# A change to a kernel

A Trainium2 kernel in Tile. Each change is traced through the code before it is run; then its result is given, and at the end why.

## The inputs

From the reference program:

~~~python
kernel_name = 'mk_conv_seq_d4_conv_nhwc64_59bde8'
~~~

The reference program's inputs, by name, type and shape:

~~~text
x: float32 [4, 64, 64, 64]
L0_conv_Wq: float32 [64, 64]
L0_conv_bq: float32 [64]
L0_conv_Wk: float32 [64, 64]
L0_conv_bk: float32 [64]
L0_conv_Wv: float32 [64, 64]
L0_conv_bv: float32 [64]
L0_conv_gamma: float32 [1]
L1_conv_w_theta: float32 [64, 8]
L1_conv_w_phi: float32 [64, 8]
L1_conv_w_g: float32 [64, 32]
L1_conv_w_o: float32 [32, 64]
L1_conv_b_o: float32 [64]
L1_conv_u_theta: float32 [8]
L1_conv_u_phi: float32 [8]
L1_conv_u_g: float32 [32]
L1_conv_u_o: float32 [64]
L1_conv_sigma: float32 []
L2_conv_gn_w: float32 [64]
L2_conv_gn_b: float32 [64]
L2_conv_Wq: float32 [64, 64]
L2_conv_bq: float32 [64]
L2_conv_Wk: float32 [64, 64]
L2_conv_bk: float32 [64]
L2_conv_Wv: float32 [64, 64]
L2_conv_bv: float32 [64]
L2_conv_Wp: float32 [64, 64]
L2_conv_bp: float32 [64]
L3_conv_gamma: float32 [64]
L3_conv_beta: float32 [64]
L3_conv_wq: float32 [64, 64]
L3_conv_bq: float32 [64]
L3_conv_wk: float32 [64, 64]
L3_conv_bk: float32 [64]
L3_conv_wv: float32 [64, 64]
L3_conv_bv: float32 [64]
L3_conv_wp: float32 [64, 64]
L3_conv_bp: float32 [64]
~~~

## The kernel

This version passes the check below. Parts that the changes do not touch are left out, as marked.

~~~python
from contextlib import ExitStack
import concourse.bass as bass
import concourse.tile as tile
from concourse import mybir
from concourse.bass import ds
from concourse.masks import make_identity
FP = mybir.dt.float32
I32 = mybir.dt.int32
AF = mybir.ActivationFunctionType
ALU = mybir.AluOpType
AX = mybir.AxisListType
PSUM = bass.MemoryType.PSUM
SUM_MIN, SUM_MAX = 1e-25, 1e30
def general_path(tc: tile.TileContext, a: dict, out: bass.AP):
    ctx = ExitStack()
    with ctx:
        nc = tc.nc
        x = a["x"]
        B, H, W, C = x.shape
        N = H * W
        P = 128
        NB = N // P
        CH = 1024
        NCH = N // CH
        const = ctx.enter_context(tc.tile_pool(name="const", bufs=1))
        small = ctx.enter_context(tc.tile_pool(name="small", bufs=4))
        xin_p = ctx.enter_context(tc.tile_pool(name="xin", bufs=2))
        xa_p = ctx.enter_context(tc.tile_pool(name="xa", bufs=2))
        qk_p = ctx.enter_context(tc.tile_pool(name="qk", bufs=1))
        v_p = ctx.enter_context(tc.tile_pool(name="v", bufs=2))
        p_p = ctx.enter_context(tc.tile_pool(name="p", bufs=9))
        pt_p = ctx.enter_context(tc.tile_pool(name="pt", bufs=3))
        o_p = ctx.enter_context(tc.tile_pool(name="o", bufs=2))
        ps_s = ctx.enter_context(tc.tile_pool(name="ps_s", bufs=2, space=PSUM))
        ps_t = ctx.enter_context(tc.tile_pool(name="ps_t", bufs=2, space=PSUM))
        ps_o = ctx.enter_context(tc.tile_pool(name="ps_o", bufs=2, space=PSUM))
        def s_tile():
            return ps_s.tile([P, CH], FP, tag="s", name="s")
        def t_tile():
            return ps_t.tile([P, 512], FP, tag="t", name="t")
        def o_tile():
            return ps_o.tile([P, 512], FP, tag="o", name="o")
        def load_x(b):
            t = xin_p.tile([P, NB, C], FP, tag="xin", name="xin")
            half = NB // 2
            src = x[b].rearrange("h w c -> (h w) c").rearrange("(t p) c -> p t c", p=P)
            nc.sync.dma_start(t[:, :half, :], src[:, :half, :])
            nc.sync.dma_start(t[:, half:, :], src[:, half:, :])
            return t
        xin = load_x(0)
        def ctile(shape, name):
            return const.tile(shape, FP, tag=name, name=name)
        def column(dst, src):
            nc.scalar.dma_start(dst, src.rearrange("(c o) -> c o", o=1))
        def rows(dst, src):
            nc.scalar.dma_start(dst, src.partition_broadcast(dst.shape[0]))
# ... lines 57 to 70 left out
        def twice(name, src):
            t = ctile([C, 2, C], name)
            for i in range(2):
                nc.scalar.dma_start(t[:, i, :], src)
            return t.rearrange("p i f -> p (i f)")
        def column_twice(name, src):
            t = ctile([P, 1], name)
            for i in range(2):
                column(t[i * C : (i + 1) * C, :], src)
            return t
# ... lines 81 to 132 left out
            def col(name):
                return ctile([r, 1], f"{name}_{n}")
            def inverse_norm(dst, squares):
                nc.scalar.activation(dst, squares, AF.Sqrt)
                nc.vector.tensor_scalar(dst, dst, 1e-12, None, ALU.add)
                nc.vector.reciprocal(dst, dst)
# ... lines 139 to 171 left out
        def scores(dst, q, blk, k, c, kk, step):
            for i in range(2):
                r = slice(i * step, i * step + kk)
                nc.tensor.matmul(
                    dst[:, ds(i * 512, 512)],
                    q[r, ds(blk * P, P)],
                    k[r, ds(c * CH + i * 512, 512)],
                    start=True, stop=True,
                )
        def project(dst, w, rhs, m, evacuate):
            for c in range(NCH):
                s = s_tile()
                for i in range(2):
                    nc.tensor.matmul(
                        s[:m, ds(i * 512, 512)], w, rhs[:, ds(c * CH + i * 512, 512)],
                        start=True, stop=True,
                    )
                evacuate(c, dst, s)
        def biased(bias):
            def evacuate(c, dst, s):
                if c % 2 == 0:
                    nc.vector.tensor_scalar(dst[:, ds(c * CH, CH)], s, bias, None, ALU.add)
                else:
                    nc.scalar.activation(dst[:, ds(c * CH, CH)], s, AF.Identity, bias=bias)
            return evacuate
        def values(v, w, bias, rhs):
            for g in range(NB // 8):
                t = t_tile().rearrange("p (i f) -> p i f", f=C)
                for i in range(8):
                    nc.tensor.matmul(t[:, i, :], rhs[:, ds((g * 8 + i) * P, P)], w, start=True, stop=True)
                nc.vector.tensor_tensor(
                    v[:, g * 8 : g * 8 + 8, 0:C], t, bias.unsqueeze(1).to_broadcast([P, 8, C]), ALU.add
                )
        def attention(q, k, v, kk, step, nch, d, group, finish):
# ... lines 206 to 209 left out
            def stage_s(u):
                blk, c = divmod(u, nch)
                if c == 0:
                    nms[blk] = small.tile([P, nch], FP, tag=f"nm{nch}", name="nm")
                s = s_tile()
                scores(s, q, blk, k, c, kk, step)
                return s
            def stage_exp(u, s):
                blk, c = divmod(u, nch)
                nm = nms[blk]
                nc.vector.tensor_reduce(nm[:, c : c + 1], s, AX.X, ALU.max, negate=True)
                p = p_p.tile([P, CH], FP, tag="p", name="p")
                nc.scalar.activation(p, s, AF.Exp, bias=nm[:, c : c + 1])
                return p
            def stage_t(u, p):
                pt = pt_p.tile([P, 8, P], FP, tag="pt", name="pt")
                for h in range(2):
                    t = t_tile().rearrange("p (i f) -> p i f", f=P)
                    for i in range(4):
                        nc.tensor.transpose(t[:, i, :], p[:, ds((4 * h + i) * P, P)], ident)
                    if h == 0:
                        nc.vector.tensor_copy(pt[:, 0:4, :], t)
                    else:
                        nc.scalar.copy(pt[:, 4:8, :], t)
                return pt
# ... lines 235 to 248 left out
            def combine(blk, o):
# ... lines 250 to 252 left out
                if i == 0:
                    on[g] = o_p.tile([P, group, d], FP, tag=f"on{d}", name="on")
                if nch == 1:
                    total = o[:, 0, :]
                else:
                    least = small.tile([P, 1], FP, tag="least", name="least")
                    nc.vector.tensor_reduce(least, nm, AX.X, ALU.min)
                    wgt = small.tile([P, nch], FP, tag="wgt", name="wgt")
                    nc.scalar.activation(wgt, nm, AF.Exp, bias=least, scale=-1.0)
                    ow = small.tile([P, nch, d], FP, tag="ow", name="ow")
# ... lines 263 to 265 left out
                    total = small.tile([P, d], FP, tag="total", name="total")
                    nc.vector.tensor_reduce(total, ow.rearrange("p c f -> p f c"), AX.X, ALU.add)
                rz = small.tile([P, 1], FP, tag="rz", name="rz")
# ... lines 269 to 282 left out
        def transposed(o, d, name):
            t = t_tile()
            for i in range(4):
                nc.tensor.transpose(t[:d, ds(i * P, P)], o[:, i, :], ident)
            oT = o_p.tile([d, 512], FP, tag=name, name=name)
            nc.scalar.copy(oT, t[:d, :])
            return oT
        def big(name):
            return qk_p.tile([P, N], FP, tag=name, name=name)
        def xa(name):
            return xa_p.tile([C, N], FP, tag="xa", name=name)
        def layer0(xin):
# ... lines 295 to 303 left out
            v = v_p.tile([P, NB, C + 1], FP, tag="v", name="v0")
            values(v, wv0, bv0, xT)
            acc = [o_tile(), o_tile(), t_tile(), t_tile()]
            LAG = 6
            ps, vs, nms, zs = {}, {}, {}, {}
            for u in range(NB * NCH + LAG):
                if u < NB * NCH:
                    i, c = divmod(u, NCH)
                    if c == 0:
                        nms[i] = small.tile([P, NCH], FP, tag="nm0", name="nm0")
                        zs[i] = small.tile([P, NCH], FP, tag="z0", name="z0")
# ... lines 315 to 318 left out
                    p = ps[u] = p_p.tile([P, CH], FP, tag="p", name="p")
                    nc.scalar.activation(p, s, AF.Exp, bias=nm[:, c : c + 1], accum_out=z[:, c : c + 1])
                    if c == NCH - 1:
                        least = small.tile([P, 1], FP, tag="least", name="least")
                        nc.vector.tensor_reduce(least, nm, AX.X, ALU.min)
                        wgt = small.tile([P, NCH], FP, tag="wgt", name="wgt")
                        nc.scalar.activation(wgt, nm, AF.Exp, bias=least, scale=-1.0)
                        nc.vector.tensor_tensor(z, z, wgt, ALU.mult)
                        rz = small.tile([P, 1], FP, tag="rz", name="rz")
# ... lines 328 to 330 left out
                        vs[i] = o_p.tile([P, NCH, C], FP, tag="vs", name="vs")
# ... lines 332 to 354 left out
        def layer1(x1):
            q, k = big("q"), big("k")
            def plain(c, dst, s):
                (nc.vector.tensor_copy if c % 2 else nc.scalar.copy)(dst[:64, ds(c * CH, CH)], s[:64, :])
            def pooled(c, dst, s):
                nc.vector.tensor_reduce(
                    dst[:96, ds(c * (CH // 4), CH // 4)].rearrange("p (a b) -> p a b", b=W // 2),
                    s[:96, :].rearrange("p (a i b j) -> p a b i j", i=2, b=W // 2, j=2),
                    AX.XY, ALU.max,
                )
            project(q, wth1, x1, 64, plain)
            project(k, wpg1, x1, 96, pooled)
            M = N // 4
            g = v_p.tile([P, M // P, D2 + 1], FP, tag="g", name="g1")
            nc.gpsimd.memset(g[:, :, D2 : D2 + 1], 1.0)
            t = t_tile().rearrange("p (i f) -> p i f", f=D2)
            for i in range(M // P):
                nc.tensor.transpose(t[:, i, :], k[64:96, ds(i * P, P)], ident[64:96, 64:96])
            nc.vector.tensor_copy(g[:, :, 0:D2], t[:, 0 : M // P, :])
            x2 = xa("x2")
            def finish(i, o):
                oT = transposed(o, D2 + 1, "oT1")
                cols = ds(i * 512, 512)
                t = t_tile()
                nc.tensor.matmul(t[:C, :], wo1, oT, start=True, stop=True)
                nc.vector.scalar_tensor_tensor(
                    x2[:, cols], t[:C, :], sigma1, x1[:, cols], ALU.mult, ALU.add
                )
            attention(q, k, g, D8, 32, 1, D2 + 1, 4, finish)
            return x2
        def inverse_deviation(dst, var, eps):
            nc.vector.tensor_scalar(dst, var, eps, None, ALU.add)
            nc.scalar.activation(dst, dst, AF.Sqrt)
            nc.vector.reciprocal(dst, dst)
        def layer2(x2):
            G = C // 2
            xc, sq = big("q"), big("k")
            grouped = lambda ap: ap.rearrange("p (g r) -> p g r", g=G)
            stat = small.tile([C, G], FP, tag="stat2", name="stat2")
            mean = small.tile([C, G], FP, tag="mean2", name="mean2")
# ... lines 395 to 403 left out
            stat = small.tile([C, G], FP, tag="stat2", name="stat2")
# ... lines 405 to 407 left out
            rstd = small.tile([C, G], FP, tag="rstd2", name="rstd2")
            inverse_deviation(rstd, t[:C, :G], 1e-5)
            fac = small.tile([C, C], FP, tag="fac2", name="fac2")
# ... lines 411 to 422 left out
            v = v_p.tile([P, NB, H + 1], FP, tag="v", name="v2")
# ... lines 424 to 437 left out
            xe = xn.rearrange("p (t r) c -> p r t c", r=2)
            for g in range(NB // 8):
                t = t_tile()
                for r in range(2):
# ... lines 442 to 449 left out
            x2v, x3v = view(x2), view(x3)
            def finish(g, o):
                for r in range(2):
                    t = t_tile()
                    rr = slice(r * C, (r + 1) * C)
                    nc.tensor.matmul(t[:C, :], wp2[rr, :], o[rr, :, 0:H], start=True, stop=True)
                    nc.vector.scalar_tensor_tensor(
                        x3v[:, r, 8 * g : 8 * g + 8, :], t[:C, :].rearrange("p (t c) -> p t c", c=H), bp2,
                        x2v[:, r, 8 * g : 8 * g + 8, :], ALU.add, ALU.add,
                    )
            attention(q, k, v, H, H, NCH, H + 1, 8, finish)
            return x3
        def layer3(x3, dst):
            h, sq = xa("h3"), big("k")
            stat = small.tile([C, 1], FP, tag="stat3", name="stat3")
# ... lines 465 to 467 left out
            mean = small.tile([C, 1], FP, tag="mean3", name="mean3")
            nc.vector.tensor_copy(mean, t[:C, 0:1])
            nc.vector.tensor_scalar(h, x3, mean, None, ALU.subtract)
            stat = small.tile([C, 1], FP, tag="stat3", name="stat3")
# ... lines 472 to 474 left out
            fac = small.tile([C, 1], FP, tag="fac3", name="fac3")
# ... lines 476 to 481 left out
            v = v_p.tile([P, NB, C + 1], FP, tag="v", name="v3")
            nc.gpsimd.memset(v[:, :, C : C + 1], 1.0)
            values(v, wv3, bv3, h)
            def finish(g, o):
                oT = transposed(o, C + 1, "oT3")
                t = t_tile().rearrange("p (i f) -> p i f", f=C)
                for i in range(4):
                    nc.tensor.matmul(t[:, i, :], oT[:, ds(i * P, P)], wp3, start=True, stop=False)
                    nc.tensor.matmul(
                        t[:, i, :], h[:, ds((g * 4 + i) * P, P)], ident[:C, :C], start=False, stop=True
                    )
                y = o_p.tile([P, 4, C], FP, tag="y", name="y")
                nc.vector.tensor_copy(y, t[:, 0:4, :])
                nc.sync.dma_start(dst[:, g * 4 : g * 4 + 4, :], y)
            attention(q, k, v, C, C, NCH, C + 1, 4, finish)
        nc.vector.tensor_scalar(wq3, wq3, 0.125, None, ALU.mult)
        nc.vector.tensor_scalar(bq3, bq3, 0.125, None, ALU.mult)
# ... lines 499 to 504 left out
def fast_path(tc: tile.TileContext, a: dict, out: bass.AP, bad, read_flag):
    nc = tc.nc
    x = a["x"]
    B, H, W, C = x.shape
    N = H * W
    P = 128
    W2 = W // 2
    S = N // 2
    NC = S // 512
    NB = N // P
    D8, D2 = C // 8, C // 2
    MID, ALONE, LATE, END = range(4)
    ctx = ExitStack()
    ctx.enter_context(tc.manual_schedule())
    pool = lambda name, bufs, **kw: ctx.enter_context(tc.tile_pool(name=name, bufs=bufs, **kw))
    const, small = pool("const", 1), pool("small", 2)
    x_p, p_p, z_p, o_p = pool("x", 13), pool("p", 14), pool("z", 2), pool("o", 2)
    ps_s, ps_a = pool("ps_s", 2, space=PSUM), pool("ps_a", 4, space=PSUM)
    s_tile = lambda: ps_s.tile([P, 1024], FP, tag="s", name="s")
    acc_tile = lambda: ps_a.tile([P, 512], FP, tag="a", name="acc")
    x_tile = lambda name: x_p.tile([P, S], FP, tag="x", name=name)
    p_tile = lambda: p_p.tile([P, 1024], FP, tag="p", name="p")
    o_tile = lambda name: o_p.tile([P, 512], FP, tag=name, name=name)
    half = lambda i: slice(i * C, (i + 1) * C)
    quarter = lambda q: slice(q * 32, q * 32 + 32)
    chunk = lambda c: ds(c * 512, 512)
    wide = lambda j: ds(j * 1024, 1024)
    every = slice(0, P)
    def tokens(ap):
        return ap.rearrange("(k r) (i w) c -> r w k i c", r=4, i=2)
    def load_x(st, parts=((slice(None), lambda r, i: nc.sync.dma_start),)):
        if "xin" not in st:
            st["xin"] = x_tile("xin").rearrange("p (k i c) -> p k i c", i=2, c=C)
        t = st["xin"]
        src = tokens(x[st["b"]])
        for ks, queue in parts:
            for r in range(4):
                for i in range(2):
                    queue(r, i)(t[r * W2 : (r + 1) * W2, ks, i, :], src[r, :, ks, i, :])
    def ctile(shape, name):
        return const.tile(shape, FP, tag=name, name=name)
    load = [nc.scalar.dma_start, nc.sync.dma_start]
    def column(name, src, reps=2):
        t = ctile([P, 1], name)
        n = P // reps
        for i in range(reps):
            load[0](t[i * n : (i + 1) * n, :], src.rearrange("(c o) -> c o", o=1))
        return t
    def rows(dst, src):
        load[0](dst, src.partition_broadcast(dst.shape[0]))
    def diagonal(name, src):
        t = ctile([P, P], name)
        nc.gpsimd.memset(t, 0.0)
        for i in range(2):
            load[0](t[half(i), half(i)], src)
        return t
    def fourfold(name, src):
        t = ctile([P, P], name)
        for i in range(2):
            for j in range(2):
                load[0](t[half(i), half(j)], src)
        return t
# ... lines 567 to 569 left out
    def load_bias(n, bq):
        load[0](form[n][1], bq.rearrange("(c o) -> c o", o=1))
    def load_form(n, at, wq, wk):
        w, b = scratch[:, at : at + P].rearrange("p (j f) -> p j f", j=2), scratch[0:C, at + P : at + P + 1]
        load[0](w[0:C, 0, :], wq)
        load[-1](w[0:C, 1, :], wk)
        form[n] = w, b, scratch[0:C, at + P + 1 : at + 3 * P + 1].rearrange("p (j f) -> p j f", j=2)
    idle = scratch[:, 12 * P : 16 * P]
    nc.vector.memset(idle, 0.0)
    def keep_busy(n):
        for _ in range(n):
            nc.tensor.matmul(s_tile()[:, 0:256], idle[:, 0:P], idle[:, 0:256], start=True, stop=True)
# ... lines 582 to 595 left out
    def twice(dst, src):
        for i in range(2):
            load[0](dst[half(i), :], src)
    def form_transposes(n, t):
        w, b, wT = form[n]
        for j in range(2):
            nc.tensor.transpose(t[0:C, ds(j * C, C)], w[0:C, j, :], ident[0:C, 0:C])
        for i in range(2):
            nc.vector.tensor_copy(wT[:, :, half(i)], t[0:C, 0 : 2 * C].rearrange("p (j f) -> p j f", j=2))
    def form_product(n, t):
        nc.tensor.matmul(t, form[n][2][:, 0, :], form[n][2][:, 1, :], start=True, stop=True)
    def form_bias(n, t):
        nc.tensor.matmul(t, form[n][2][:, 1, :], form[n][1], start=True, stop=True)
    def form_scaled(n, i, t, factor):
        nc.vector.tensor_scalar(blocks[n][i], t, factor, None, ALU.mult)
# ... lines 611 to 615 left out
    NCHECK = B * (NB + 2 * 16 + 2 * NC * 16)
    all_z, all_r = ctile([P, NCHECK], "all_z"), ctile([P, NCHECK], "all_r")
    checks = [0]
    def check_columns(n):
        i = checks[0]
        checks[0] += n
        return all_z[:, i : i + n], all_r[:, i : i + n]
    minus_half = ctile([P, W2], "minus_half")
    nc.gpsimd.memset(minus_half, -0.5)
    def inverse_root(dst, src, steps=0):
        n = src.shape[-1]
        nc.gpsimd.tensor_tensor(dst, src, minus_half[:, 0:n], ALU.pow)
        yield from [MID] * steps
        t = small.tile([P, W2], FP, tag="newton", name="newton")[:, 0:n]
        nc.vector.tensor_tensor(t, dst, dst, ALU.mult)
        nc.vector.tensor_tensor(t, t, src, ALU.mult)
        nc.vector.tensor_scalar(t, t, -0.5, 1.5, ALU.mult, ALU.add)
        nc.vector.tensor_tensor(dst, dst, t, ALU.mult)
    now = [0]
    due, before, urgent = {}, {}, []
    later = []
    flag = []
    back = {"gen": iter(()), "at": None, "credit": 0.0, "tempo": 1.0, "alone": -1}
    def background(tempo, *phases):
        def pieces():
            for ph in phases:
                yield from ph
        assert back["at"] is None
        back.update(gen=pieces(), credit=0.0, tempo=tempo)
        back["at"] = next(back["gen"], None)
    def drain():
        while back["at"] is not None:
            while urgent:
                urgent.pop(0)[1]()
            back["at"] = next(back["gen"], None)
    def ready(place):
        at = back["at"]
        if place == LATE and back["alone"] == now[0]:
            return False
        return back["credit"] >= 1.0 and (at == place or place == MID and at == ALONE)
    def urgent_now():
        return urgent and urgent[0][0] <= now[0]
    def advance(place):
        if place == MID and urgent_now():
            back["alone"] = now[0]
            urgent.pop(0)[1]()
        elif ready(place):
            if back["at"] == ALONE:
                back["alone"] = now[0]
            back["credit"] -= 1.0
            back["at"] = next(back["gen"], None)
    def step(first=None):
        back["credit"] = min(back["credit"] + back["tempo"], 3.0)
        for f in before.pop(now[0], ()):
            f()
        if first is not None:
            first()
        work = due.pop(now[0], [])
        for n, f in enumerate(work[:2]):
            if n == 1:
                advance(MID)
            split = n == 1 and ready(LATE)
            f(lambda: advance(LATE)) if split else f()
        for f in work[2:]:
            f()
        if len(work) < 2:
            advance(MID)
            advance(LATE)
        passes = list(later)
        later.clear()
        for f in passes:
            f()
        advance(END)
        now[0] += 1
    def until(st, *names):
        while not all(n in st for n in names):
            yield MID
    def parts(within, whole):
        if within is None or whole:
            yield slice(0, 512)
            if within is not None:
                within()
        else:
            yield slice(0, 256)
            within()
            yield slice(256, 512)
    def banks(on):
        if on == "both" and now[0] < 2:
            bank = [acc_tile(), acc_tile()]
            return bank, bank
        s = s_tile()
        bank = [s[:, chunk(i)] for i in range(2)]
        return bank if on == "both" else s, bank
    def evacuate(on, dst, src, bias=None):
# ... lines 710 to 722 left out
    def project(on, dst, w, rhs, bias=None, exchanged=False):
        for j in range(NC // 2):
            yield MID
            s, bank = banks(on)
            for i in range(2):
                for e in range(2):
                    nc.tensor.matmul(
                        bank[i][half(e), :], w[half(i), half(e)],
                        rhs[half(i), chunk(2 * j + (1 - e if exchanged else e))], start=True, stop=True,
                    )
            evacuate(on, dst[:, wide(j)], s, bias)
    def swapped(name, t):
        o = x_tile(name)
        for i in range(2):
            nc.sync.dma_start(o[half(i), :], t[half(1 - i), :])
        return o
# ... lines 739 to 754 left out
    def transposed(on, st):
        xin = st.pop("xin")
        xT = st["x"] = x_tile("xT")
        for g in range(2):
            yield MID
            s, bank = banks(on)
            for i in range(8):
                nc.tensor.transpose(bank[i // 4][:, ds(i % 4 * P, P)], xin[:, g * 8 + i, :, :].rearrange("p i c -> p (i c)"), ident)
            evacuate(on, xT[:, wide(g)], s)
    def load_blocks(st):
        st["xin"] = t = x_tile("xin")
        src = x[st["b"]].rearrange("h (i w) (q c) -> i q w h c", i=2, q=2)
        for i in range(2):
            for q in range(2):
                nc.sync.dma_start(t[quarter(2 * i + q), :].rearrange("p (h c) -> p h c", c=32), src[i, q])
    def transposed_blocks(st):
        xin = st.pop("xin")
        xT = st["x"] = x_tile("xT")
        for g in range(2):
            yield MID
            nc.vector.transpose(xT[:, wide(g)], xin[:, wide(g)])
    def before0(on, st):
        yield from transposed_blocks(st)
        q = x_tile("q")
        yield from project(on, q, blocks[0][0], st["x"], blocks[0][1])
        st["q"] = q, swapped("q_swapped", q)
        st["v"] = x_tile("v").rearrange("p (j f) -> p j f", f=C)
        yield from values(st["v"], wv0, st["x"], bv0)
    def first_queries(st):
        st["q"] = x_tile("q"), x_tile("q_swapped")
        st["v"] = x_tile("v").rearrange("p (j f) -> p j f", f=C)
        A, col = blocks[0]
        st["todo"] = [project("both", q, A, st["x"], col, exchanged=n == 1) for n, q in enumerate(st["q"])]
        for g in st["todo"]:
            next(g)
        yield from first_half(st)
    def first_half(st):
        for g in st["todo"]:
            yield MID
            next(g)
    def second_half(st, v):
        yield from values(v, wv0, st["x"], bv0)
        for g in st.pop("todo"):
            yield MID
            for _ in g:
                pass
    def layer0(st):
        q, k, v = st.pop("q"), st["x"], st.pop("v")
        pairs = NB * NC // 2
        acc, ps, zs, scaled = {}, {}, {}, {}
        zsum, rz = check_columns(NB)
        def queries(m, i, e):
            c, n = divmod(m // 2, 4)
            return q[(c + i) % 2][half(i), ds(c // 2 * 1024 + m % 2 * 512 + n * P + e * C, C)]
        def first(u):
            m, c = divmod(u, NC)
            if c == 0:
                zs[m] = small.tile([P, NC], FP, tag="z0", name="z0")
            s = s_tile()
            for i in range(2):
                for e in range(2):
                    nc.tensor.matmul(
                        s[half(e), chunk(i)], queries(m, i, e), k[half(i), chunk(c)], start=True, stop=True
                    )
            p = ps[u] = p_tile()
            z = zs[m][:, c : c + 1]
            if back["at"] in (LATE, END):
                nc.scalar.activation(p, s, AF.Exp)
                nc.vector.tensor_reduce(z, p, AX.X, ALU.add)
            else:
                nc.scalar.activation(p, s, AF.Exp, accum_out=z)
            if c == NC - 1:
                nc.vector.tensor_reduce(zsum[:, m : m + 1], zs.pop(m), AX.X, ALU.add)
                nc.vector.reciprocal(rz[:, m : m + 1], zsum[:, m : m + 1])
        def scale(t):
            vs = scaled[t] = z_p.tile([P, C], FP, tag="vs", name="vs", bufs=1)
            for e in range(2):
                if 0 <= t - e < pairs:
                    m = 2 * (t - e) // NC
                    nc.scalar.activation(
                        vs[half(e), :], v[half(e), m, :], AF.Copy, scale=rz[half(e), m : m + 1]
                    )
        def add(t, e, n, vs, cols):
            if 0 <= t < pairs:
                m, c = divmod(2 * t + n, NC)
                if m == 0 and e == 0 and c not in acc:
                    acc[c] = acc_tile()
                for i in range(2):
                    nc.tensor.matmul(
                        acc[c][half(i), cols], vs[half(e), :], ps[2 * t + n][half(e), chunk(i)][:, cols],
                        start=(m == 0 and e == 0), stop=(m == NB - 1 and e == 1),
                    )
                    yield
        def adds(t, n, within=None):
            for cols in parts(within, t * 2 < NC or t >= pairs - NC // 2):
                lower, upper = add(t, 0, n, scaled[t], cols), add(t - 1, 1, n, scaled[t], cols)
                for row_tile in (lower, upper) * 3:
                    next(row_tile, None)
            if n == 1:
                del scaled[t]
                for u in (2 * t - 2, 2 * t - 1):
                    ps.pop(u, None)
        def finish(cs):
            xT = st["x"]
            for c in cs:
                nc.vector.scalar_tensor_tensor(xT[:, chunk(c)], acc.pop(c), gamma0, xT[:, chunk(c)], ALU.mult, ALU.add)
            if not acc:
                st["done0"] = True
        start = now[0]
        for t in range(pairs + 1):
            g = start + t + 3
            before.setdefault(g, []).append(lambda t=t: scale(t))
            due.setdefault(g, []).extend([lambda *within, t=t, n=n: adds(t, n, *within) for n in range(2)])
        for g, cs in ((2, (0, 1)), (3, (2, 3))):
            due[start + pairs + g].append(lambda cs=cs: finish(cs))
        for t in range(pairs):
            step(lambda: (first(2 * t), first(2 * t + 1)))
        return start + pairs + 4
    def layer1(on, st, bank):
        yield from until(st, "done0")
        x1 = st["x"]
        th = x_tile("th")
        yield MID
        s = s_tile()
        for j in range(2):
            for e in range(2):
                for i in range(2):
                    q = 2 * e + (i ^ j)
                    nc.tensor.matmul(
                        s[quarter(q), chunk(i)], wth1[half(i), quarter(q)], x1[half(i), chunk(2 * j + e)],
                        start=True, stop=True,
                    )
        evacuate(on, th[:, wide(0)], s)
        M = N // 4
        NK = M // P
        rest = x_tile("pg")
        pgs = rest[:, 0 : M // 2], rest[:, M // 2 : M]
        g = rest[:, M : M + NK * 32].rearrange("p (k f) -> p k f", f=32)
        for j in range(NC // 2):
            yield MID
            s = s_tile()
            for i in range(2):
                for d in range(2):
                    nc.tensor.matmul(
                        s[half(d), chunk(i)], wpg1[half(i), :], x1[half(i), chunk(2 * j + d)], start=True, stop=True
                    )
            nc.vector.tensor_reduce(
                pgs[0][:, ds(j * 256, 256)].rearrange("p (a b) -> p a b", b=16),
                s.rearrange("p (a i b j) -> p a b i j", i=2, b=16, j=2), AX.XY, ALU.max,
            )
        for d in range(2):
            nc.sync.dma_start(pgs[1][half(d), :], pgs[0][half(1 - d), :])
        yield MID
        s = s_tile()
        for n in range(NK // 2):
            nc.tensor.transpose(s[:, ds(n * P, P)], pgs[0][:, ds(n * P, P)], ident)
        by_key = s[:, 0:512].rearrange("p (k f) -> p k f", f=C)
        nc.vector.tensor_copy(g[:, :, 0:24], by_key[:, :, 8:32])
        nc.vector.tensor_copy(g[:, :, 24:32], by_key[:, :, 40:48])
        yield MID
        ps, accs, zaccs, os = {}, {}, {}, {}
        def scores(j, k):
            ss = [s_tile() for e in range(2)]
            n, d = divmod(k, 2)
            for m in range(2):
                for e in range(2):
                    for i in range(2):
                        r = slice((2 * e + i) * 32, (2 * e + i) * 32 + D8)
                        nc.tensor.matmul(
                            ss[e][half(m), chunk(i)], pgs[0 if e == d else 1][r, ds(n * P + m * C, C)],
                            th[r, chunk(i ^ j)], start=True, stop=True,
                        )
            ps[j, k] = pk = [p_tile() for e in range(2)]
            for e in range(2):
                nc.scalar.activation(pk[e], ss[e], AF.Exp)
            if k == 0:
                return lambda: None
            if k == 1:
                zaccs[j] = x_tile("zacc1").rearrange("p (e f) -> p e f", e=2)
            zs = [ps[j, 0][e] if k == 1 else zaccs[j][:, e, :] for e in range(2)]
            def accumulate():
                for e in range(2):
                    nc.vector.tensor_tensor(zaccs[j][:, e, :], zs[e], pk[e], ALU.add)
            return accumulate
        def add(j, k):
            if k == (NK - 1 if bank else 0):
                os[j] = o_tile("o1")
            if k == 0 and bank:
                accs[j] = acc_tile()
            acc = accs[j] if bank else s_tile()[:, 0:512]
            for q in range(4):
                nc.tensor.matmul(
                    acc[quarter(q), :], g[:, k, :], ps[j, k][q // 2][:, chunk(q % 2)],
                    start=(k == 0 or not bank), stop=(k == NK - 1 or not bank),
                )
            if k > 0:
                del ps[j, k]
            if k == 1:
                del ps[j, 0]
            if not bank and k > 0:
                nc.vector.tensor_tensor(os[j], os[j], acc, ALU.add)
            elif not bank or k == NK - 1:
                nc.scalar.copy(os[j], acc)
        def normalise(j):
            zsums = small.tile([P, 4 * 16], FP, tag="zsums1", name="zsums1")
            for e in range(2):
# ... lines 961 to 964 left out
                nc.vector.tensor_reduce(zsums[:, ds(e * 32, 32)], t.rearrange("p (n k) -> p n k", k=32), AX.X, ALU.add)
            del zaccs[j]
            yield MID
            s = s_tile()
# ... lines 969 to 984 left out
        def last(j):
            s = s_tile()
            for e in range(2):
                for i in range(2):
                    nc.tensor.matmul(s[half(i), chunk(e)], wo1[half(e), half(i ^ j)], os[j][half(e), :], start=True, stop=True)
            del os[j]
            nc.vector.scalar_tensor_tensor(x1[:, wide(j)], s, bo1, x1[:, wide(j)], ALU.add, ALU.add)
        def finish(j):
            yield from normalise(j)
            yield MID
            yield ALONE
            last(j)
        todo = [(j, k) for j in range(2) for k in range(NK)]
        for n in range(len(todo) + 1):
# ... lines 999 to 1002 left out
            if n:
                if not bank:
                    yield END
                elif n == len(todo):
                    yield LATE
                add(*todo[n - 1])
            if accumulate and bank:
                later.append(accumulate)
            elif accumulate:
                accumulate()
        if bank:
            for j in range(2):
                yield from finish(j)
        else:
            ends = [finish(j) for j in range(2)]
            at = [next(end) for end in ends]
            while at[0] is not None:
                if at[0] == ALONE:
                    yield ALONE
                    at[0] = next(ends[0], None)
                yield at[1]
                at = [at[0] if at[0] != at[1] else next(ends[0], None), next(ends[1], None)]
        st["done1"] = True
    blocked = lambda t: t.rearrange("p (b f) -> p b f", f=32)
# ... lines 1027 to 1040 left out
    def divide(dst, t, r):
        n = r.shape[-1]
        nc.vector.tensor_tensor(dst, blocked(t), r.unsqueeze(2).to_broadcast([P, n, 32]), ALU.mult)
    def turn(o, zsums, spread):
        t = o_tile("turned") if spread is None else p_tile()[:, 0:512]
        r = sums(zsums)[1]
        nc.vector.transpose(t, o)
        if spread is None:
            divide(blocked(t), t, r)
            return t
        u = o_tile("turned")
        split = lambda t: t.rearrange("p (j n f) -> p j n f", n=2, f=32)
        r = r.rearrange("p (j n) -> p j n", n=2).unsqueeze(3).to_broadcast([P, 8, 2, 32])
        nc.vector.tensor_tensor(u.rearrange("p (n j f) -> p j n f", n=2, f=32), split(t), r, ALU.mult)
        return spread(u)
    def attention(st, last, not_before, name, final=None, spread=None):
        q, k, v = st.pop("q"), st.pop("k"), st.pop("v")
        ps, accs, zaccs, zsums, os = {}, {}, {}, {}, {}
        pairs = NC * NB // 2
        def first(u):
            c, j = divmod(u, NB)
            s = s_tile()
            for i in range(2):
                for e in range(2):
                    nc.tensor.matmul(
                        s[half(e), chunk(i)], k[(j + i) % 2][half(i), ds(j // 2 * P + e * C, C)], q[half(i), chunk(c)],
                        start=True, stop=True,
                    )
            p = ps[u] = p_tile()
            nc.scalar.activation(p, s, AF.Exp)
            if j == 1:
                zaccs[c] = z_p.tile([P, 1024], FP, tag="zacc", name="zacc")
            if j >= 1:
                p0 = ps[u - 1] if j == 1 else zaccs[c]
                add = lambda: nc.vector.tensor_tensor(zaccs[c], p0, p, ALU.add)
                later.append(add) if j % 2 or urgent_now() or ready(MID) else add()
            if j == NB - 1:
                later.append(lambda: turn_blocks(c))
        def turn_blocks(c):
            t = p_tile()
            nc.vector.transpose(t, zaccs.pop(c))
            def sum_blocks():
                zsums[c] = small.tile([P, 32], FP, tag="zsums", name="zsums")
                nc.vector.tensor_reduce(zsums[c], t.rearrange("p (n k) -> p n k", k=32), AX.X, ALU.add)
            later.append(sum_blocks)
        def then(u, within=None):
            c, j = divmod(u, NB)
            if j == 0:
                accs[c] = [acc_tile() for _ in range(2)]
            p = ps.pop(u)
            for cols in parts(within, j in (0, NB - 1)):
                for e in range(2):
                    for i in range(2):
                        nc.tensor.matmul(
                            accs[c][e][half(i), cols], v[half(e), j, :], p[half(e), chunk(i)][:, cols],
                            start=(j == 0), stop=(j == NB - 1),
                        )
            if c == NC - 1 and j == NB - 1 and final is not None:
                final(accs.pop(c), zsums.pop(c))
            elif j == NB - 1:
                o = os[c] = o_tile("o")
                acc = accs.pop(c)
                nc.scalar.copy(o, acc[0])
                nc.vector.tensor_tensor(o, o, acc[1], ALU.add)
                urgent.append((now[0] + 2, lambda: os.update({c: turn(os[c], zsums.pop(c), spread)})))
                end = now[0] + (4 if spread is None else 6)
                urgent.append((end, lambda: last(c, os.pop(c))))
                if c == NC - 1:
                    urgent.append((end, lambda: st.update({name: True})))
        start = now[0]
        for t in range(pairs):
            g = max(start + t + 2, not_before + t // 2)
            due.setdefault(g, []).extend([lambda *within, u=u: then(u, *within) for u in (2 * t, 2 * t + 1)])
        for t in range(pairs):
            step(lambda: (first(2 * t), first(2 * t + 1)))
        return 0
    def summed(dst, w, src):
        n = src.shape[-1]
        s = s_tile()
        for i in range(2):
            for e in range(2):
                nc.tensor.matmul(s[half(e), ds(i * 512, n)], w[half(i), half(e)], src[half(i), :], start=True, stop=True)
        nc.vector.tensor_reduce(dst, s.rearrange("p (i n) -> p n i", i=2)[:, 0:n, :], AX.X, ALU.add)
    def before2(on, st):
        x2 = st["x"]
        G = H // 2
        xc, xn = x_tile("xc"), x_tile("xn")
        grouped = lambda ap: ap.rearrange("p (g r) -> p g r", r=S // G)
        small_tile = lambda name: small.tile([P, G], FP, tag=name, name=name)
# ... lines 1130 to 1157 left out
        fac = small.tile([P, G, 2], FP, tag="fac2", name="fac2")
# ... lines 1159 to 1163 left out
        for i in range(4):
# ... lines 1165 to 1169 left out
            )
        del xc, xcv
        q, k = x_tile("q"), x_tile("k")
        for g in range(W2 // 8):
            yield MID
            s = s_tile()
            for n in range(4):
                a, e = divmod(n, 2)
                for i in range(2):
                    for f in range(2):
# ... lines 1180 to 1183 left out
            for j, t in enumerate((q, k)):
                nc.vector.tensor_tensor(
                    t[:, chunk(g)].rearrange("p (n c) -> p n c", c=C),
                    s.rearrange("p (n j c) -> p n j c", j=2, c=C)[:, :, j, :],
                    bqk2[:, j, :].unsqueeze(1).to_broadcast([P, 8, C]), ALU.add,
# ... lines 1189 to 1193 left out
        for g in range(2):
            yield MID
            s = s_tile()
            for i in range(2):
                for e in range(2):
                    nc.tensor.matmul(
                        s[half(e), chunk(i)], wv2[half(i), :], xe[half(i), e, 2 * g : 2 * g + 2, :],
                        start=True, stop=True,
                    )
            for i in range(2):
                nc.vector.tensor_tensor(
                    v[:, 2 * g : 2 * g + 2, i, :, :], s[:, chunk(i)].rearrange("p (g n h) -> p g n h", g=2, h=H),
                    bv2.unsqueeze(1).unsqueeze(1).to_broadcast([P, 2, 4, H]), ALU.add,
                )
    def layer2(st, not_before):
        xv = st["x"].rearrange("p (h g j f) -> p g j f h", h=H, j=4, f=2)
        def spread(t):
            o = o_tile("residual")
            for f in range(2):
                for m in range(2):
                    for n in range(2):
                        nc.sync.dma_start(o[quarter(2 * f + n), ds(m * 256, 256)], t[quarter(2 * f + m), ds(n * 256, 256)])
            return o
# ... lines 1217 to 1232 left out
    def before3(on, st):
        yield from until(st, "done2")
        h = st["x"]
        col = lambda name: small.tile([P, 1], FP, tag=name, name=name)
        stat = small.tile([P, 2], FP, tag="stat3", name="stat3")
        sums, mean = col("sums3"), col("mean3")
# ... lines 1239 to 1246 left out
        stat = small.tile([P, 2], FP, tag="stat3", name="stat3")
        for i in range(2):
# ... lines 1249 to 1252 left out
            else:
                nc.vector.tensor_tensor(sq[:, wide(i)], h[:, wide(i)], h[:, wide(i)], ALU.mult)
                nc.vector.tensor_reduce(stat[:, i : i + 1], sq[:, wide(i)], AX.X, ALU.add)
        del sq
        yield MID
        sums = col("sums3")
# ... lines 1259 to 1273 left out
    def layer3(st, not_before):
        h = st.pop("x"), st["k"][1]
        dst = out[st["b"]].rearrange("(j e b) (i w) (q f) -> j e b i w q f", e=2, b=16, i=2, q=2)
        def residual(c):
            t = o_tile("residual")
            for e in range(2):
                nc.vector.transpose(t[half(e), :], h[0 if e == c % 2 else 1][half(e), chunk(c // 2 * 2 + e)])
            return t
        def store(c, t, rows, queues):
            for n in range(4):
                e, q = divmod(n, 2)
                queues[n % len(queues)](
                    dst[c // 2, e, rows, c % 2, :, q, :].rearrange("b w f -> w b f"), blocked(t[quarter(n), :])[:, rows, :]
                )
        def last(c, t):
            nc.vector.tensor_tensor(t, t, residual(c), ALU.add)
            store(c, t, slice(0, 16), [nc.sync.dma_start])
        def final(acc, zsums):
            z_columns, r_columns = sums(zsums)
            rest_in_range(z_columns, r_columns)
            t = o_tile("turned")
            parts = [slice(m * 256, m * 256 + 256) for m in range(2)]
            os = [o_tile("o")[:, 0:256] for _ in parts]
            for o, cols in zip(os, parts):
                nc.scalar.copy(o, acc[0][:, cols])
            for m, (o, cols) in enumerate(zip(os, parts)):
                nc.vector.tensor_tensor(o, o, acc[1][:, cols], ALU.add)
                nc.vector.transpose(t[:, cols], o)
                if m == 0:
                    set_bad = count_bad()
                divide(blocked(t[:, cols]), t[:, cols], r_columns[:, m * 8 : m * 8 + 8])
                if m == 0:
                    set_bad()
                nc.vector.tensor_tensor(t[:, cols], t[:, cols], kept[0][:, cols], ALU.add)
            flag.append(read_flag())
            for m in range(2):
                store(NC - 1, t, slice(m * 8, m * 8 + 8), [nc.sync.dma_start, nc.scalar.dma_start])
        kept = []
        ends = st["b"] == B - 1
        if ends:
            before.setdefault(now[0] + NC * NB // 2 - 8, []).append(lambda: later.append(lambda: kept.append(residual(NC - 1))))
        return attention(st, last, not_before, "done3", final if ends else None)
    def alone(*phases):
        background(1.0, *phases)
        drain()
    s0, s1, s2, s3 = state
    def rest(phase):
        yield MID
        yield from phase
# ... lines 1323 to 1386 left out
    at = 10 * C
# ... lines 1388 to 1398 left out
    def constants():
# ... lines 1400 to 1425 left out
        row_sum = small.tile([P, 1], FP, tag="row_sum", name="row_sum")
# ... lines 1427 to 1433 left out
        def inverse_norm(dst, squares):
            t = columns("squares")
            nc.vector.tensor_scalar(t, squares, 1e-37, None, ALU.max)
            yield from inverse_root(dst, t, 1)
            nc.vector.tensor_tensor(dst, dst, t, ALU.mult)
            nc.vector.tensor_scalar(dst, dst, 1e-12, None, ALU.add)
            nc.vector.reciprocal(dst, dst)
        columns = lambda name: small.tile([P, 4], FP, tag=name, name=name)
# ... lines 1442 to 1483 left out
    def pause(n):
        yield from [MID] * n
    def loads(st):
        yield MID
        load_blocks(st)
# ... lines 1489 to 1523 left out
    def most_in_range():
        assert checks[0] == NCHECK - count
        for i, (seen, bound) in enumerate(((all_z, SUM_MAX), (all_r, 1.0 / SUM_MIN))):
            seen = seen[:, 0 : NCHECK - count]
            nc.vector.tensor_scalar(seen, seen, bound, None, ALU.is_le)
            nc.vector.tensor_reduce(in_range[:, count + i : count + i + 1], seen, AX.X, ALU.min)
    def rest_in_range(z, r):
        assert checks[0] == NCHECK
        nc.gpsimd.tensor_scalar(in_range[:, 0:count], z, SUM_MAX, None, ALU.is_le)
        nc.gpsimd.tensor_scalar(in_range_r, r, 1.0 / SUM_MIN, None, ALU.is_le)
        nc.gpsimd.tensor_tensor(in_range[:, 0:count], in_range[:, 0:count], in_range_r, ALU.mult)
    def count_bad():
        nc.vector.tensor_reduce(least, in_range, AX.X, ALU.min)
        t = acc_tile()
        nc.tensor.matmul(t[0:1, 0:1], least, ones[:, 0:1], start=True, stop=True)
        return lambda: nc.vector.tensor_scalar(bad, t[0:1, 0:1], -1.0, float(P), ALU.mult, ALU.add)
# ... lines 1540 to 1546 left out
def conv_seq_kernel(tc: tile.TileContext, a: dict, out: bass.AP):
    nc = tc.nc
    with tc.tile_pool(name="flag", bufs=1) as flag:
        bad = flag.tile([1, 1], I32, name="bad")
        n_bad = fast_path(tc, a, out, bad, lambda: nc.values_load(
            bad[0:1, 0:1], min_val=0, max_val=128, skip_runtime_bounds_check_because="it is a count of 128 partitions"
        ))
        with tc.If(n_bad > 0):
            general_path(tc, a, out)
_INS = [
# ... lines 1557 to 1564 left out
def kernel(**inputs):
# ... lines 1566 to 1572 left out
    for name in _INS:
# ... lines 1574 to 1577 left out
        args[name] = nc.dram_tensor(
# ... lines 1579 to 1581 left out
    out = nc.dram_tensor("out_0_dram", shape, FP, kind="ExternalOutput").ap()
# ... lines 1583 to 1587 left out
~~~

## The check

Each version is built for the chip and then run in the instruction-level simulator with its race detector on. The run must end, and the outputs must be finite and agree with the reference within bounds. A version can fail by a data race, a semaphore race, a deadlock, NaN or inf, wrong values, a read of memory that it has not written, or a refusal by the build. The simulator fills memory that was never written with NaN and refuses most reads of bytes that still belong to an earlier tile. Tile gives a tile its slot at its first write; tiles of one tag take their slots in the order in which the code first writes them, while other ready work may be reordered; a deadlock over slots is found when the kernel is built.

## Change 1, to the kernel above

~~~diff
--- before.py
+++ after.py
@@ -826,34 +826,28 @@
             if c == NC - 1:
                 nc.vector.tensor_reduce(zsum[:, m : m + 1], zs.pop(m), AX.X, ALU.add)
                 nc.vector.reciprocal(rz[:, m : m + 1], zsum[:, m : m + 1])
-        def scale(t):
-            vs = scaled[t] = z_p.tile([P, C], FP, tag="vs", name="vs", bufs=1)
-            for e in range(2):
-                if 0 <= t - e < pairs:
-                    m = 2 * (t - e) // NC
-                    nc.scalar.activation(
-                        vs[half(e), :], v[half(e), m, :], AF.Copy, scale=rz[half(e), m : m + 1]
-                    )
-        def add(t, e, n, vs, cols):
-            if 0 <= t < pairs:
-                m, c = divmod(2 * t + n, NC)
-                if m == 0 and e == 0 and c not in acc:
-                    acc[c] = acc_tile()
-                for i in range(2):
-                    nc.tensor.matmul(
-                        acc[c][half(i), cols], vs[half(e), :], ps[2 * t + n][half(e), chunk(i)][:, cols],
-                        start=(m == 0 and e == 0), stop=(m == NB - 1 and e == 1),
-                    )
-                    yield
+        def scale(m):
+            vs = scaled[m] = z_p.tile([P, C], FP, tag="vs", name="vs")
+            nc.scalar.activation(vs, v[:, m, :], AF.Copy, scale=rz[:, m : m + 1])
+        def add(t, e, n, cols):
+            m, c = divmod(2 * t + n, NC)
+            if c not in acc:
+                acc[c] = acc_tile()
+            for i in range(2):
+                nc.tensor.matmul(
+                    acc[c][half(i), cols], scaled[m][half(e), :], ps[2 * t + n][half(e), chunk(i)][:, cols],
+                    start=(m == 0 and e == n), stop=(m == NB - 1 and e != n),
+                )
+                yield
         def adds(t, n, within=None):
             for cols in parts(within, t * 2 < NC or t >= pairs - NC // 2):
-                lower, upper = add(t, 0, n, scaled[t], cols), add(t - 1, 1, n, scaled[t], cols)
-                for row_tile in (lower, upper) * 3:
-                    next(row_tile, None)
+                for row_tiles in zip(add(t, 0, n, cols), add(t, 1, 1 - n, cols)):
+                    pass
             if n == 1:
-                del scaled[t]
-                for u in (2 * t - 2, 2 * t - 1):
-                    ps.pop(u, None)
+                for u in (2 * t, 2 * t + 1):
+                    ps.pop(u)
+                if t % (NC // 2) == NC // 2 - 1:
+                    del scaled[2 * t // NC]
         def finish(cs):
             xT = st["x"]
             for c in cs:
@@ -861,15 +855,16 @@
             if not acc:
                 st["done0"] = True
         start = now[0]
-        for t in range(pairs + 1):
+        for t in range(pairs):
             g = start + t + 3
-            before.setdefault(g, []).append(lambda t=t: scale(t))
+            if t % (NC // 2) == 0:
+                before.setdefault(g, []).append(lambda m=2 * t // NC: scale(m))
             due.setdefault(g, []).extend([lambda *within, t=t, n=n: adds(t, n, *within) for n in range(2)])
-        for g, cs in ((2, (0, 1)), (3, (2, 3))):
+        for g, cs in ((1, (0, 1)), (2, (2, 3))):
             due[start + pairs + g].append(lambda cs=cs: finish(cs))
         for t in range(pairs):
             step(lambda: (first(2 * t), first(2 * t + 1)))
-        return start + pairs + 4
+        return start + pairs + 3
     def layer1(on, st, bank):
         yield from until(st, "done0")
         x1 = st["x"]
~~~

### Trace

1. The diff, hunk by hunk.
- Hunk 1, `scale`: indexed by block `m`, one 128-partition activation from `v[:, m, :]` and `rz[:, m]`; tag `vs` loses `bufs=1` and takes the 2 slots of `z_p`.
- Hunk 1, `add`: reads `scaled[m]`; `acc[c]` (tag `a`, PSUM, 4 slots) is made on `c not in acc`; flags become `e == n` and `e != n`.
- Hunk 1, `adds`: `zip(add(t, 0, n, cols), add(t, 1, 1 - n, cols))` replaces the lagged pair; `ps` and `scaled` are dropped sooner.
- Hunk 2: the loop runs to `pairs`; `scale` every second `t`; `finish` and the return value one step earlier.

2. Numbers. `for g, cs in ((1, (0, 1)), (2, (2, 3)))` names four chunks, so NC = 4, S = 2048, N = 4096, NB = 32, `pairs` = 64. `v` is an `x_tile` of 2048 columns with `f=C` and 32 blocks, so C = 64. Trip t covers u = 2t and 2t+1, with m = t // 2: chunks 0, 1 for even t, chunks 2, 3 for odd t.

3. Is `rz[:, m]` written before `scale(m)` reads it? `first(u)` writes it when `c == NC - 1`, u = 4m+3, t = 2m+1, step start+2m+1. `scale(m)` is placed at g = start+2m+3. For m = 0: written at start+1, read at start+3. For m = 31: written at start+63, read at start+65. `nc.vector.reciprocal(rz[:, m : m + 1], zsum[:, m : m + 1])` covers all 128 partitions, matching the wider read. The operands are fp32 in SBUF with a [128, 1] scale pointer, legal on ScalarE. The writer of `v`, `values`, is partly left out; the halves `v[half(0), m, :]` and `v[half(1), m, :]` read now are the union read before.

4. Lifetime of `scaled[m]`. `step` runs `before` ahead of `due`, so `scale(m)` at start+2m+3 precedes `adds(2m, 0)` in that step. `adds(2m+1, 1)` at start+2m+4 deletes `scaled[2 * t // NC]`: t = 1 gives 0, t = 33 gives 16, t = 63 gives 31. `scale(m+1)` comes at start+2m+5, after all readers of m in code order. With 2 slots it takes the slot of m-1, whose readers are two steps older. SBUF grows by 256 bytes per partition. No cycle over slots forms.

5. Does `zip` issue every matmul? Each generator yields after i = 0 and after i = 1. `zip` pulls A0, B0, A1, B1, then A ends with nothing left in B. Four matmuls per column range. For t = 0:
- n = 0: A is e = 0, u = 0, `acc[0]`; B is e = 1, u = 1, `acc[1]`.
- n = 1: A is e = 0, u = 1, `acc[1]`; B is e = 1, u = 0, `acc[0]`.
Each u gets both halves e once. Both p tiles are read in both calls and popped only at n == 1, after the loop over `cols`.

6. Flags. Inside `add`, `n` is the third argument. First call: `add(t,0,0)` and `add(t,1,1)` have e == n, so start is set for m = 0 on the first write to each chunk. Second call: `add(t,0,1)` and `add(t,1,0)` have e != n, no start, and stop for m = 31. For t = 1 the same holds for `acc[2]` and `acc[3]`. Could a second start clear another group's bits? The Trainium skill, "PSUM — Partial Sum Buffer", says a start clears the whole bank on the quadrants written. i = 0 writes partitions 0-63, i = 1 partitions 64-127: different quadrants. A column split would give two starts in one quadrant, but `t * 2 < NC` makes t = 0, 1 whole, which are exactly the m = 0 trips; `t >= pairs - NC // 2` makes t = 62, 63 whole, exactly m = 31.

7. Row tiles and banks. e selects partitions 0-63 or 64-127 of `scaled[m]` and p, hence the row tile. The Trainium skill, "PSUM — Partial Sum Buffer", says two row tiles may not write one bank at once, and Tile gives two TensorE instructions queue order only. The sequence for t = 0, as (rows, bank, output half):
- (e0, acc0, h0), (e1, acc1, h0), (e0, acc0, h1), (e1, acc1, h1)
- (e0, acc1, h0), (e1, acc0, h0), (e0, acc1, h1), (e1, acc0, h1)
Within a call the two row tiles have different banks. Across the calls, each bank and quadrant passes from one row tile to the other: (acc1, h0) is written by e1 at position 2 and by e0 at position 5; (acc0, h0) at 1 and 6; (acc1, h1) at 4 and 7; (acc0, h1) at 3 and 8.

8. Can position 5 overlap position 2? Position 5 uses array tile (e0, h0), last used among these eight by position 1, not position 2. The Trainium skill, "TensorE: Matmul & The Clock Gate", says matmuls start and end in program order, but that matmuls on different tiles run together, starting a few ns apart. The four tiles of one call can therefore be in flight together; among these eight, position 5 is held only by position 1 on its own tile, and in-order completion puts the end of 2 after the end of 1. Among these eight, no later e1 matmul or earlier-ending rule places the end of 2 before the start of 5. The two calls themselves put no semaphore between them: `advance(MID)` between the calls issues work only when some is ready. For these eight alone, the overlap window is open.

9. The removed code for comparison of gaps. `add(t, 0, n)` and `add(t - 1, 1, n)` use chunks of different parity of t: at t = 1, e0 writes `acc[2]`, `acc[3]` and e1 writes `acc[0]`, `acc[1]`. A bank changed row tile only between steps, with eight score matmuls of `first` in between, covering all four array tiles twice and waiting on `s` slots. The lag kept the hand-over apart; the change moves it inside one step. At whole trips such as t = 0, positions 4 and 5 are both in the bank of `acc[1]`, from different row tiles, though on different quadrants.

10. The tail. `due` keys now run to start+66. `finish((0, 1))` is at start+65, after `adds(62, ·)`, the last writers of chunks 0 and 1; `finish((2, 3))` at start+66 follows `adds(63, ·)`. Both keys exist, and `work[2:]` runs them last. `acc.pop(c)` is not followed by another `add` on that chunk, so `c not in acc` allocates four tiles only. The return start+67 is one past the last finish, as `not_before` for the next `acc_tile()` pairs; the callers are left out.

11. Weighing. Values, flags, lifetimes and slots close on printed lines in steps 3 to 6 and 10. The one fault left is steps 7 and 8: writes from row tiles e1 and e0 to the same bank and quadrant of `acc[1]`, with queue order only, first met at t = 0 between `adds(0, 0)` and `adds(0, 1)`. An intervening wait from background work could hide it on some trips, not plausibly on all 64. The forecast is a PSUM bank conflict reported as a data race; a pass remains possible if the matmuls in between count as ordering.

Verdict before the run: it fails with a data race (chance of passing: 42 in 100).

### Result

The version failed with a data race.

~~~text
PsumBankConflict: PSUM bank conflict (core 0): PE WRITE(acc_408) and the earlier PE WRITE(acc_408) both use PSUM bank 7, partitions 0-31, and nothing orders them: the earlier instruction is PE instruction #130 and engine PE is only synchronized with PE instructions through #124. PSUM collision: two Tensor Engine matmuls from different row tiles (stationary operands at SBUF partitions 64 and 0, tiling mode 64x64) write the same PSUM bank quadrant (partitions 0-63 and 0-63) without ordering. The PE array runs different row tiles of one tiling mode concurrently; on trn2 this is NRT error 1004 (PSUM_COLLISION) at 4 or more fp32 columns per matmul and silently wrong sums at 1-2 columns.
Prior Instruction I-409 :  PE Matmult out=[dt.float32@acc_408_set:[[512, 64], [1, 512]]] in=[dt.float32@p_275_set+65536:[[1024, 64], [1, 512]], dt.float32@vs_388_set+4096:[[64, 64], [1, 64]]] start_tensor_calc=True stop_tensor_calc=False tile_size=(64, 64) tile_position=(64, 0) 
Current Instruction I-419 :  PE Matmult out=[dt.float32@acc_408_set:[[512, 64], [1, 512]]] in=[dt.float32@p_275_set:[[1024, 64], [1, 512]], dt.float32@vs_388_set:[[64, 64], [1, 64]]] start_tensor_calc=False stop_tensor_calc=False tile_size=(64, 64) tile_position=(0, 0) 
~~~

## Trying a fix

Steps 7 and 8 found it: I-409 (`start=True`, stationary at partition 64) and I-419 (stationary at 0) are positions 2 and 5 on `acc[1]`, `acc_408`. The repair must remove the row-tile hand-over; since `scaled[m]` spans 128 partitions, one full-height matmul can sum both halves.

~~~diff
--- before.py
+++ after.py
@@ -830,5 +830,5 @@
             vs = scaled[m] = z_p.tile([P, C], FP, tag="vs", name="vs")
             nc.scalar.activation(vs, v[:, m, :], AF.Copy, scale=rz[:, m : m + 1])
-        def add(t, e, n, cols):
+        def add(t, n, cols):
             m, c = divmod(2 * t + n, NC)
             if c not in acc:
@@ -836,12 +836,10 @@
             for i in range(2):
                 nc.tensor.matmul(
-                    acc[c][half(i), cols], scaled[m][half(e), :], ps[2 * t + n][half(e), chunk(i)][:, cols],
-                    start=(m == 0 and e == n), stop=(m == NB - 1 and e != n),
+                    acc[c][half(i), cols], scaled[m], ps[2 * t + n][:, chunk(i)][:, cols],
+                    start=(m == 0), stop=(m == NB - 1),
                 )
-                yield
         def adds(t, n, within=None):
             for cols in parts(within, t * 2 < NC or t >= pairs - NC // 2):
-                for row_tiles in zip(add(t, 0, n, cols), add(t, 1, 1 - n, cols)):
-                    pass
+                add(t, n, cols)
             if n == 1:
                 for u in (2 * t, 2 * t + 1):
~~~

Each `acc[c]` quadrant is now written by matmuls of one full-height row tile, so queue order suffices. Both halves are summed in the contraction; each u starts at m = 0 and stops at m = 31 on whole columns. Layer 1's `add` already uses 128-row operands with narrower column tiles. Slot counts stay as traced. The remaining risk is the earlier finish and `not_before` in left-out callers, previously hidden behind this stop. Chance of passing: 86 in 100.

The patched version passed the check.

The pass confirms that one 128-row contraction per output half cures the fault: no bank in `adds` changes row tile any more. It was not run on a chip. "must remove the row-tile hand-over" is too strong: a semaphore wait at each hand-over would also do. It is the accumulation of each chunk c, not each u, that starts at m = 0 and stops at m = 31, since u = 4m + c. The patch keeps the block-wide `scale` and the lag-free schedule, and gives up the pairing of two 64-row tiles.

## Why change 1 failed

The Trainium skill, "PSUM — Partial Sum Buffer", requires software to order different row tiles on one bank; queue order is not enough. On a chip it is error 1004 at 4 or more columns, here 512. Before the change, `bufs=1` on `vs` protected these lines: each step's `scale(t)` waited for the matmuls of t-1 that read the slot, and those of t waited for `scale(t)`. After the change, positions 2 and 5 read one `scaled[0]` within one step, so no rewrite of the slot stands between them, and `bufs=1` alone would not have ordered them.

The trace in hindsight. The forecast was right. Steps 7 and 8 decided it, and step 11 named the right trip. Step 9 was right that the lag put the hand-over between steps, but wrong to credit the protection there to the eight score matmuls of `first`: the ordering came from the single `vs` slot, rewritten each step, and from t = 61 on the steps fall past the 64 that call this layer's `first`. Steps 1 and 4 saw `bufs=1` go and missed the wait removed with it. The result settles step 11's doubt: the matmuls in between do not order the pair. Step 1 was wrong that `scaled` is dropped sooner: the old code deleted it in the step that wrote it, and the change keeps it for two steps. Steps 3 and 10 rested in part on left-out lines, so step 11 claimed too much in saying that they close on printed lines. The patched version kept the two `vs` slots and passed.

To carry over. When a change re-pairs matmuls with stationary operands at different partitions, list (row tile, bank, quadrant) in issue order and find a semaphore chain or an explicit drain at each hand-over of a bank's quadrant between row tiles of one tiling mode. Check whether a removed `bufs=1` or a less frequent rewrite of the stationary tile was that chain. Where the two halves only sum into one output, a single full-height contraction needs no hand-over.
